# Regrouping of the sparse expert batches and re-placing their block schedule among the attention steps

A Trainium2 kernel in raw Bass, reviewed for correctness before it was run.

## The reference

~~~python
import numpy as np
import jax
import jax.numpy as jnp
def _softmax(x, axis=-1):
    return jax.nn.softmax(x, axis=axis)
def _gelu(x):
    return jax.nn.gelu(x, approximate=True)
def _silu(x):
    return jax.nn.silu(x)
def _sigmoid(x):
    return jax.nn.sigmoid(x)
def _layernorm(x, axis=-1, eps=1e-05):
    m = jnp.mean(x, axis=axis, keepdims=True)
    v = jnp.var(x, axis=axis, keepdims=True)
    return (x - m) / jnp.sqrt(v + eps)
def _scatter_add(tgt, idx, src, axis=0):
    return tgt.at[idx].add(src)
def _segment_sum(src, seg, n):
    return jax.ops.segment_sum(src, seg, n)
kernel_name = 'mk_seq_postln_d1_jaxref_r8_4de9b0'
def setup_inputs(seed: int=0):
    np.random.seed(seed)
    _w = jnp.asarray
    def _L0_attn_setup():
        import jax, jax.numpy as jnp
        import numpy as np
        B, N, DIM = (4, 128, 128)
        HEADS, DH = (16, 64)
        INNER = HEADS * DH
        PROJ_H = max(16, DH // 8)
        TOP_K = 32
        TEMP = 1.0
        SCALE = DH ** (-0.5)
        LN_EPS = 1e-05
        def _soma_gate(token_feat, ln_g, ln_b, w1, b1, w2, b2):
            mu = token_feat.mean(axis=-1, keepdims=True)
            var = token_feat.var(axis=-1, keepdims=True)
            H = (token_feat - mu) * jax.lax.rsqrt(var + LN_EPS) * ln_g + ln_b
            h = jax.nn.gelu(H @ w1.T + b1, approximate=False)
            scores = (h @ w2.T + b2)[..., 0]
            scores = scores / (TEMP + 1e-12)
            topk_vals, topk_idx = jax.lax.top_k(scores, TOP_K)
            b_idx = jnp.arange(scores.shape[0])[:, None]
            scores = jnp.full_like(scores, -1000000000.0).at[b_idx, topk_idx].set(topk_vals)
            return jax.nn.sigmoid(scores)
        key = jax.random.key(seed)
        ks = jax.random.split(key, 9)
        s = 0.02
        return {'x': jax.random.normal(ks[0], (B, N, DIM), dtype=jnp.float32), 'w_qkv': jax.random.normal(ks[1], (3 * INNER, DIM), dtype=jnp.float32) * s, 'w_out': jax.random.normal(ks[2], (DIM, INNER), dtype=jnp.float32) * s, 'b_out': jnp.zeros((DIM,), dtype=jnp.float32), 'ln_g': jnp.ones((DH,), dtype=jnp.float32), 'ln_b': jnp.zeros((DH,), dtype=jnp.float32), 'w1': jax.random.normal(ks[3], (PROJ_H, DH), dtype=jnp.float32) * s, 'b1': jnp.zeros((PROJ_H,), dtype=jnp.float32), 'w2': jax.random.normal(ks[4], (1, PROJ_H), dtype=jnp.float32) * s, 'b2': jnp.zeros((1,), dtype=jnp.float32)}
    _L0_attn_in = _L0_attn_setup()
    def _L0_ffn_setup():
        import jax, jax.numpy as jnp
        import numpy as np
        EMB = 128
        HEADS = 16
        SEQ = 256
        LATENT = 64
        N_EXP = 8
        TOP_K = 2
        EXP_DIM = 256
        BATCH = 2
        EPS = 1e-06
        def _rmsnorm(x, g):
            return x * jax.lax.rsqrt(jnp.mean(x * x, axis=-1, keepdims=True) + EPS) * g
        def _mla(h, Wq, Wdkv, Wuk, Wuv, Wo):
            B, S, D = h.shape
            hd = D // HEADS
            q = (h @ Wq).reshape(B, S, HEADS, hd)
            c = h @ Wdkv
            k = (c @ Wuk).reshape(B, S, HEADS, hd)
            v = (c @ Wuv).reshape(B, S, HEADS, hd)
            scores = jnp.einsum('bqhd,bkhd->bhqk', q, k) / jnp.sqrt(jnp.asarray(hd, h.dtype))
            causal = jnp.tril(jnp.ones((S, S), bool))
            scores = jnp.where(causal, scores, jnp.asarray(-1000000000.0, h.dtype))
            a = jax.nn.softmax(scores, axis=-1)
            out = jnp.einsum('bhqk,bkhd->bqhd', a, v).reshape(B, S, D)
            return out @ Wo
        def _moe(h, gate_w, w1, w2):
            B, S, D = h.shape
            t = h.reshape(B * S, D)
            logits = t @ gate_w
            top_v, top_i = jax.lax.top_k(logits, TOP_K)
            gates = jax.nn.softmax(top_v, axis=-1)
            T = t.shape[0]
            combine = jnp.zeros((T, N_EXP), t.dtype).at[jnp.arange(T)[:, None], top_i].add(gates)
            hid = jax.nn.silu(jnp.einsum('td,edh->teh', t, w1))
            ye = jnp.einsum('teh,ehd->ted', hid, w2)
            out = jnp.einsum('te,ted->td', combine, ye)
            return out.reshape(B, S, D)
        key = jax.random.key(seed)
        ks = jax.random.split(key, 12)
        s = 0.02
        return {'x': jax.random.normal(ks[0], (BATCH, SEQ, EMB), jnp.float32), 'g1': jnp.ones((EMB,), jnp.float32), 'Wq': jax.random.normal(ks[1], (EMB, EMB), jnp.float32) * s, 'Wdkv': jax.random.normal(ks[2], (EMB, LATENT), jnp.float32) * s, 'Wuk': jax.random.normal(ks[3], (LATENT, EMB), jnp.float32) * s, 'Wuv': jax.random.normal(ks[4], (LATENT, EMB), jnp.float32) * s, 'Wo': jax.random.normal(ks[5], (EMB, EMB), jnp.float32) * s, 'g2': jnp.ones((EMB,), jnp.float32), 'gate_w': jax.random.normal(ks[6], (EMB, N_EXP), jnp.float32) * s, 'w1': jax.random.normal(ks[7], (N_EXP, EMB, EXP_DIM), jnp.float32) * s, 'w2': jax.random.normal(ks[8], (N_EXP, EXP_DIM, EMB), jnp.float32) * s}
    _L0_ffn_in = _L0_ffn_setup()
    _d = {'L0_attn_x': _L0_attn_in['x'], 'L0_attn_w_qkv': _L0_attn_in['w_qkv'], 'L0_attn_w_out': _L0_attn_in['w_out'], 'L0_attn_b_out': _L0_attn_in['b_out'], 'L0_attn_ln_g': _L0_attn_in['ln_g'], 'L0_attn_ln_b': _L0_attn_in['ln_b'], 'L0_attn_w1': _L0_attn_in['w1'], 'L0_attn_b1': _L0_attn_in['b1'], 'L0_attn_w2': _L0_attn_in['w2'], 'L0_attn_b2': _L0_attn_in['b2'], 'L0_ffn_g1': _L0_ffn_in['g1'], 'L0_ffn_Wq': _L0_ffn_in['Wq'], 'L0_ffn_Wdkv': _L0_ffn_in['Wdkv'], 'L0_ffn_Wuk': _L0_ffn_in['Wuk'], 'L0_ffn_Wuv': _L0_ffn_in['Wuv'], 'L0_ffn_Wo': _L0_ffn_in['Wo'], 'L0_ffn_g2': _L0_ffn_in['g2'], 'L0_ffn_gate_w': _L0_ffn_in['gate_w'], 'L0_ffn_w1': _L0_ffn_in['w1'], 'L0_ffn_w2': _L0_ffn_in['w2']}
    _x0 = _d['L0_attn_x']
    _d['L0_attn_x'] = jax.random.normal(jax.random.fold_in(jax.random.key(seed), 1), (8, 512, 128), dtype=_x0.dtype)
    del _x0
    return _d
def reference(L0_attn_x, L0_attn_w_qkv, L0_attn_w_out, L0_attn_b_out, L0_attn_ln_g, L0_attn_ln_b, L0_attn_w1, L0_attn_b1, L0_attn_w2, L0_attn_b2, L0_ffn_g1, L0_ffn_Wq, L0_ffn_Wdkv, L0_ffn_Wuk, L0_ffn_Wuv, L0_ffn_Wo, L0_ffn_g2, L0_ffn_gate_w, L0_ffn_w1, L0_ffn_w2):
    def _L0_attn_ref(x, w_qkv, w_out, b_out, ln_g, ln_b, w1, b1, w2, b2):
        import jax, jax.numpy as jnp
        import numpy as np
        B, N, DIM = (4, 128, 128)
        HEADS, DH = (16, 64)
        INNER = HEADS * DH
        PROJ_H = max(16, DH // 8)
        TOP_K = 32
        TEMP = 1.0
        SCALE = DH ** (-0.5)
        LN_EPS = 1e-05
        def _soma_gate(token_feat, ln_g, ln_b, w1, b1, w2, b2):
            mu = token_feat.mean(axis=-1, keepdims=True)
            var = token_feat.var(axis=-1, keepdims=True)
            H = (token_feat - mu) * jax.lax.rsqrt(var + LN_EPS) * ln_g + ln_b
            h = jax.nn.gelu(H @ w1.T + b1, approximate=False)
            scores = (h @ w2.T + b2)[..., 0]
            scores = scores / (TEMP + 1e-12)
            topk_vals, topk_idx = jax.lax.top_k(scores, TOP_K)
            b_idx = jnp.arange(scores.shape[0])[:, None]
            scores = jnp.full_like(scores, -1000000000.0).at[b_idx, topk_idx].set(topk_vals)
            return jax.nn.sigmoid(scores)
        Bx, Nx, _ = x.shape
        qkv = x @ w_qkv.T
        q, k, v = jnp.split(qkv, 3, axis=-1)
        to_heads = lambda t: t.reshape(Bx, Nx, HEADS, DH).transpose(0, 2, 1, 3)
        q, k, v = (to_heads(q), to_heads(k), to_heads(v))
        dots = jnp.einsum('bhid,bhjd->bhij', q, k) * SCALE
        q_mean = q.mean(axis=1)
        gate = _soma_gate(q_mean, ln_g, ln_b, w1, b1, w2, b2)
        dots = dots * (gate[:, None, :, None] * gate[:, None, None, :])
        attn = jax.nn.softmax(dots, axis=-1)
        out = jnp.einsum('bhij,bhjd->bhid', attn, v)
        out = out.transpose(0, 2, 1, 3).reshape(Bx, Nx, INNER)
        return out @ w_out.T + b_out
    def _L0_ffn_ref(x, g1, Wq, Wdkv, Wuk, Wuv, Wo, g2, gate_w, w1, w2):
        import jax, jax.numpy as jnp
        import numpy as np
        EMB = 128
        HEADS = 16
        SEQ = 256
        LATENT = 64
        N_EXP = 8
        TOP_K = 2
        EXP_DIM = 256
        BATCH = 2
        EPS = 1e-06
        def _rmsnorm(x, g):
            return x * jax.lax.rsqrt(jnp.mean(x * x, axis=-1, keepdims=True) + EPS) * g
        def _mla(h, Wq, Wdkv, Wuk, Wuv, Wo):
            B, S, D = h.shape
            hd = D // HEADS
            q = (h @ Wq).reshape(B, S, HEADS, hd)
            c = h @ Wdkv
            k = (c @ Wuk).reshape(B, S, HEADS, hd)
            v = (c @ Wuv).reshape(B, S, HEADS, hd)
            scores = jnp.einsum('bqhd,bkhd->bhqk', q, k) / jnp.sqrt(jnp.asarray(hd, h.dtype))
            causal = jnp.tril(jnp.ones((S, S), bool))
            scores = jnp.where(causal, scores, jnp.asarray(-1000000000.0, h.dtype))
            a = jax.nn.softmax(scores, axis=-1)
            out = jnp.einsum('bhqk,bkhd->bqhd', a, v).reshape(B, S, D)
            return out @ Wo
        def _moe(h, gate_w, w1, w2):
            B, S, D = h.shape
            t = h.reshape(B * S, D)
            logits = t @ gate_w
            top_v, top_i = jax.lax.top_k(logits, TOP_K)
            gates = jax.nn.softmax(top_v, axis=-1)
            T = t.shape[0]
            combine = jnp.zeros((T, N_EXP), t.dtype).at[jnp.arange(T)[:, None], top_i].add(gates)
            hid = jax.nn.silu(jnp.einsum('td,edh->teh', t, w1))
            ye = jnp.einsum('teh,ehd->ted', hid, w2)
            out = jnp.einsum('te,ted->td', combine, ye)
            return out.reshape(B, S, D)
        x = x + _mla(_rmsnorm(x, g1), Wq, Wdkv, Wuk, Wuv, Wo)
        x = x + _moe(_rmsnorm(x, g2), gate_w, w1, w2)
        return x
    x = L0_attn_x
    x = _layernorm(x + _L0_attn_ref(x, L0_attn_w_qkv, L0_attn_w_out, L0_attn_b_out, L0_attn_ln_g, L0_attn_ln_b, L0_attn_w1, L0_attn_b1, L0_attn_w2, L0_attn_b2), axis=-1)
    x = _layernorm(x + _L0_ffn_ref(x, L0_ffn_g1, L0_ffn_Wq, L0_ffn_Wdkv, L0_ffn_Wuk, L0_ffn_Wuv, L0_ffn_Wo, L0_ffn_g2, L0_ffn_gate_w, L0_ffn_w1, L0_ffn_w2), axis=-1)
    return x
_drawn_inputs = setup_inputs
def setup_inputs(seed=0):
    import zlib
    import numpy as np
    out = dict(_drawn_inputs(seed))
    spreads = {'L0_attn_b_out': (0.0, 0.1),
     'L0_attn_ln_g': (1.0, 0.6),
     'L0_attn_ln_b': (0.0, 0.8),
     'L0_attn_b1': (0.0, 0.8),
     'L0_ffn_g1': (1.0, 0.6),
     'L0_ffn_g2': (1.0, 0.6)}
    factors = {'L0_attn_w_qkv': 8.0,
     'L0_attn_w_out': 8.0,
     'L0_attn_w1': 8.0,
     'L0_attn_w2': 8.0,
     'L0_ffn_Wq': 8.0,
     'L0_ffn_Wdkv': 8.0,
     'L0_ffn_Wuk': 8.0,
     'L0_ffn_Wuv': 8.0,
     'L0_ffn_Wo': 8.0,
     'L0_ffn_gate_w': 4.802,
     'L0_ffn_w1': 4.219,
     'L0_ffn_w2': 4.203}
    for name, (base, spread) in spreads.items():
        noise = np.random.default_rng([zlib.crc32(name.encode()), seed]).standard_normal(out[name].shape)
        drawn = base * np.exp(spread * noise) if base else spread * noise
        out[name] = jnp.asarray(drawn.astype(out[name].dtype))
    for name, factor in factors.items():
        out[name] = (out[name] * factor).astype(out[name].dtype)
    return out
~~~

## The kernel before

This version passed the check below.

Parts that the change does not touch are left out, as marked.

~~~python
from contextlib import ExitStack
import numpy as np
import concourse.bass as bass
from concourse import mybir
ALU = mybir.AluOpType
ACT = mybir.ActivationFunctionType
AX = mybir.AxisListType.X
F32 = mybir.dt.float32
F32R = mybir.dt.float32r
BF16 = mybir.dt.bfloat16
NEG_MAX = float(np.finfo(np.float32).min)
ds = bass.ds
B, T, D = 8, 512, 128
P = 128
C = T // P
NC = B * C
H, DH = 16, 64
INNER = H * DH
NI = INNER // P
HALF = T // 2
TOPK = 32
HB = P // TOPK
NH = B // HB
GH = 16
LN_EPS = 1e-5
RMS_EPS = 1e-6
MH, MD = 16, 8
LAT = 64
NG = MH // 4
R = 32
SHIFT = 3 * MD
NE, EH = 8, 256
BIG = -1e30
GROUPS = [(0, 1), (2, 3), (4, 5), (6,)]
DENSE = B - 1
GROUP_OF = {b: g for g, batches in enumerate(GROUPS) for b in batches}
CHUNKS = [C * len(batches) for batches in GROUPS]
BLOCKS = [2 * n + NE - 1 for n in CHUNKS]
UNIT = 4
GROUP_UNITS = [-(-n // UNIT) for n in BLOCKS]
SORTED = P * max(BLOCKS)
W_RING = 8
ROUND = 2.0 ** 23
ROUNDS_FROM = 6
WARM, IN_GATE, IN_SELECT, IN_SPREAD, IN_SOFTMAX, ROWS_EARLY = 7, 10, 5, 2, 5, 2
WEIGHTED = [slice(0, 10), slice(10, 16)]
class Chain:
    def __init__(self, eng, sem):
        self.eng, self.sem, self.n, self.base = eng, sem, 0, 0
    def __call__(self, ins):
        self.n += 1
        ins.then_inc(self.sem, 1)
        self.eng.wait_ge(self.sem, self.base + self.n)
def head_at(k):
    return 2 * (k % (H // 2)) + k // (H // 2)
def gated_attention(nc, keep, x, xT, wqkvT, woutT, b_out, ln_g, ln_b, w1gT, b1g, w2gT, b2g):
    X, ident, SR, delta = keep["X"], keep["ident"], keep["SR"], keep["delta"]
    ctx = ExitStack()
    with ctx:
        def sb(name, shape, dt=F32):
            return ctx.enter_context(nc.sbuf_tensor(name, shape, dt))
        def sem(name):
            return ctx.enter_context(nc.semaphore(name))
        XT, WQKV, Xg, Xc = (keep[n] for n in ("XT", "WQKV", "Xg", "Xc"))
        WOUT = keep["WOUT"]
        room = sb("room", [P, 8, T])
        Fc, sq = (room[:, 2 * i:2 * i + 2, :].rearrange("p k (a t) -> p (k a) t", a=2) for i in range(2))
        var, hid = room[:, 4, :], room[:, 5, :]
        wsum = sb("wsum", [P, 3, DH])
        wmean = sb("wmean", [P, 2])
        Wc = sb("Wc", [P, DH])
        w1raw = sb("w1raw", [P, 2 * GH])
        w1g = sb("w1g", [P, 2 * GH])
        gcol = sb("gcol", [P, 1])
        eps, spare = keep["eps"], sb("spare", [P, 1])
        bcol = sb("bcol", [P, 1])
        ones64 = sb("ones64", [P, 2 * GH])
        b1col = sb("b1col", [P, 1])
        cbias = sb("cbias", [P, 1])
        w2col = sb("w2col", [P, 1])
        w2sel = sb("w2sel", [P, B])
        b2col = sb("b2col", [B, 1])
        bout = sb("bout", [1, D])
        ones8 = sb("ones8", [1, B])
        WvT = XT[:, 0:INNER].rearrange("p (i d) -> p i d", d=D)
        Wvo = sb("Wvo", [P, D])
        selh = sb("selh", [B, NH, P], BF16)
        slotb = sb("slotb", [B, T], BF16)
        rcol = sb("rcol", [P, 1])
        iota32 = sb("iota32", [P, TOPK])
        scores, mask, pos, slot = (XT[0:B, T * i:T * i + T] for i in range(4, 8))
        gv, ones = room[0:B, 6, :], room[:, 7, :]
        cur = room[0:B, 2:4, :]
        top8 = sb("top8", [B, 8])
        slotT = sb("slotT", [P, B, C])
        gT = sb("gT", [P, B, C])
        GR = sb("GR", [P, NC, 2 * TOPK + 1])
        xm = sb("xm", [P, B])
        QK0 = XT[:, 0:2 * NI * P].rearrange("p (i t) -> p i t", t=P)
        WVO, VW0 = sb("WVO", [P, H, D]), XT[:, 2 * INNER:4 * INNER].rearrange("p (k d) -> p k d", d=D)
        S0 = room[:, 0, :].rearrange("p (h t) -> p h t", t=TOPK)
        BDT = room[:, 4:8, :].rearrange("p k (q t) -> p (k q) t", t=P)
        mx = sb("mx", [P, 5, H])
        base = keep["base"]
        base_all, base_in = keep["base_all"], keep["base_in"]
        bank = [ctx.enter_context(nc.psum_tensor(f"a{i}", [P, 512], F32)) for i in range(8)]
        ld_gate, ld_x, ld_w = sem("ld_gate"), sem("ld_x"), sem("ld_w")
        ld_xT = [sem(f"ld_xT{j}") for j in range(4)]
        ld_wq = [sem(f"ld_wq{k}") for k in range(2)]
        ones_ready, wc_only, ld_w1, w1_ready, xm_ready = (
            sem(n) for n in ("ones_ready", "wc_only", "ld_w1", "w1_ready", "xm_ready"))
        zeroed, consts = sem("zeroed"), sem("consts")
        wc_ready, cb_ps = sem("wc_ready"), sem("cb_ps")
        f_ps, f_sb, v_done, g_ps, std_ready, hpre, gelu, sc_ps = (
            sem(n) for n in ("f_ps", "f_sb", "v_done", "g_ps", "std_ready", "hpre", "gelu", "sc_ps"))
        sc_sb, sig, slot_ready, slotb_ready, slotT_ps, slotT_sb, sr_ps, gr_ready = (
            sem(n) for n in ("sc_sb", "sig", "slot_ready", "slotb_ready", "slotT_ps", "slotT_sb", "sr_ps", "gr_ready"))
        bdT_zero, masks = sem("bdT_zero"), sem("masks")
        wv_ps, wv_sb, wvo_ps, wvo_sb = (sem(n) for n in ("wv_ps", "wv_sb", "wvo_ps", "wvo_sb"))
        xs_ps, xg_sb, xs_sb, qk_ps, q_sb, k_sb, v_ps, v_sb, base_ps, base_sb = (
            sem(n) for n in ("xs_ps", "xg_sb", "xs_sb", "qk_ps", "q_sb", "k_sb", "v_ps", "v_sb", "base_ps", "base_sb"))
        base_out = keep["base_out"]
        s_ps, m_ready, s_shift, s_exp, em, bdT_ready, dl_ps = (
            sem(n) for n in ("s_ps", "m_ready", "s_shift", "s_exp", "em", "bdT_ready", "dl_ps"))
        ld_next = sem("ld_next")
        wqk_ps, w1_scaled = sem("wqk_ps"), sem("w1_scaled")
        dve_own, pool_own, act_own = sem("dve_own"), sem("pool_own"), sem("act_own")
        var_in, gate_in = (bank[6], bank[5]), (bank[2], bank[3])
        block = ctx.enter_context(nc.Block())
        @block.sync
        def _(sp):
            for k in range(2):
                half = slice(INNER // 2 * k, INNER // 2 * k + INNER // 2)
                sp.dma_start(WQKV[:, half], wqkvT[:, half]).then_inc(ld_wq[k], 16)
            for j in range(4):
                sp.dma_start(XT[:, 2 * T * j:2 * T * (j + 1)], xT[:, 2 * T * j:2 * T * (j + 1)]).then_inc(ld_xT[j], 16)
            sp.dma_start(WQKV[:, INNER:3 * INNER], wqkvT[:, INNER:3 * INNER]).then_inc(ld_w, 16)
            sp.dma_start(WOUT[:, :, :], woutT.rearrange("(c p) d -> p c d", p=P)).then_inc(ld_w, 16)
            sp.dma_start(X[:, :, :], x).then_inc(ld_x, 16)
            sp.dma_start(bout[:, :], b_out).then_inc(ld_w, 16)
            for tile, src in keep["loads"]:
                sp.dma_start(tile, src).then_inc(ld_next, 16)
            sp.wait_ge(ld_next, 16 * len(keep["loads"]))
            for n in range(NH):
                rows = slice(HB * n, HB * n + HB)
                sp.wait_ge(base_sb, n + 1)
                sp.dma_start(keep["rows"][rows, :], base[:, n, :]).then_inc(base_out[n], 16)
                if n == 0:
                    sp.wait_ge(base_out[0], 16)
# ... lines 150 to 358 left out
        def _(act):
            A = nc.scalar.activation
# ... lines 361 to 433 left out
        def _(dve):
            V_ = nc.vector
# ... lines 436 to 472 left out
            dve.wait_ge(slotT_ps, 1)
            V_.tensor_copy(slotT[:, :, :], bank[1][:, 0:B * C].rearrange("p (c b) -> p b c", b=B))
            V_.tensor_copy(gT[:, :, :], bank[1][:, 64:64 + B * C].rearrange("p (c b) -> p b c", b=B)
                           ).then_inc(slotT_sb, 1)
            dve.wait_ge(slotT_sb, 1)
            for n in range(NH):
                half = slice(NC // 2 * n, NC // 2 * n + NC // 2)
                s3, g3 = (tile[:, :, :].rearrange("p b c -> p (b c)")[:, half].unsqueeze(2).broadcast_to(
                    [P, NC // 2, TOPK]) for tile in (slotT, gT))
                i3 = iota32[:, :].unsqueeze(1).broadcast_to([P, NC // 2, TOPK])
                V_.memset(GR[:, half, 2 * TOPK:], 1.0 / T)
                own(V_.tensor_tensor(GR[:, half, TOPK:2 * TOPK], s3, i3, ALU.is_equal))
                V_.tensor_tensor(GR[:, half, 0:TOPK], GR[:, half, TOPK:2 * TOPK], g3, ALU.mult).then_inc(gr_ready, 1)
            def centred(n):
                v = bank[4 + n][:, 0:HB * (2 * TOPK + 1)].rearrange("p (b k) -> p b k", b=HB)
                return V_.tensor_tensor(Xc[:, P * n:P * n + P].rearrange("p (b k) -> p b k", b=HB),
                                        v[:, :, TOPK:2 * TOPK],
                                        xm[:, HB * n:HB * n + HB].unsqueeze(2).broadcast_to([P, HB, TOPK]), ALU.subtract)
            dve.wait_ge(xs_ps, 1)
            v = bank[4][:, 0:HB * (2 * TOPK + 1)].rearrange("p (b k) -> p b k", b=HB)
            V_.tensor_copy(Xg[:, 0:P].rearrange("p (b k) -> p b k", b=HB), v[:, :, 0:TOPK]).then_inc(xg_sb, 1)
            own(V_.tensor_copy(xm[:, 0:HB], v[:, :, 2 * TOPK]))
            centred(0).then_inc(xs_sb, 1)
            dve.wait_ge(sr_ps, 1)
            for n in range(NH):
                V_.tensor_scalar(SR[:, n, :], bank[6 + n][:, :], rcol[:, :], None, ALU.is_equal)
            for g in range(2):
                dve.wait_ge(qk_ps, 2 * g + 1)
                V_.tensor_scalar(QK0[:, 4 * g:4 * g + 4, :], bank[g][:, :].rearrange("p (k t) -> p k t", k=4),
                                 DH ** -0.5, None, ALU.mult).then_inc(q_sb, 1)
            m, e_, total, r, u = (mx[:, k, :] for k in range(5))
            for odd in range(2):
                heads = slice(NI * odd, NI * odd + NI)
                src = bank[2 * odd][:, 0:NI * TOPK].rearrange("p (k t) -> p k t", t=TOPK)
                dve.wait_ge(s_ps, odd + 1)
                own(V_.tensor_reduce(m[:, heads], src, AX, ALU.max))
                V_.tensor_scalar(m[:, heads], m[:, heads], 0.0, None, ALU.max).then_inc(m_ready, 1)
                dve.wait_ge(m_ready, odd + 1)
                V_.tensor_tensor(S0[:, heads, :], src, m[:, heads].unsqueeze(2).broadcast_to([P, NI, TOPK]),
                                 ALU.subtract).then_inc(s_shift, 1)
            dve.wait_ge(bdT_zero, 1)
            for odd in range(2):
                heads = slice(NI * odd, NI * odd + NI)
                dve.wait_ge(em, odd + 1)
                dve.wait_ge(s_exp, odd + 1)
                last = V_.tensor_reduce(total[:, heads], S0[:, heads, :], AX, ALU.add)
            own(last)
            V_.tensor_tensor(S0, S0, e_.unsqueeze(2).broadcast_to([P, H, TOPK]), ALU.subtract)
            own(V_.scalar_tensor_tensor(out=total, in0=e_, scalar=float(T - TOPK), in1=total, op0=ALU.mult,
                                        op1=ALU.add))
            own(V_.reciprocal(r, total))
            for heads in WEIGHTED:
                own(V_.tensor_tensor(S0[:, heads, :], S0[:, heads, :], r[:, heads].unsqueeze(2).broadcast_to(
                    [P, heads.stop - heads.start, TOPK]), ALU.mult))
                for a in range(HB):
                    rows = slice(TOPK * a, TOPK * a + TOPK)
                    last = V_.transpose(BDT[rows, heads, rows], S0[rows, heads, :])
                last.then_inc(bdT_ready, 1)
            dve.wait_ge(base_in[0], 16)
            for b in range(ROWS_EARLY):
                ts = slice(C * b, C * b + C)
                V_.tensor_tensor(X[:, ts, :], X[:, ts, :], base_all[:, b, :].unsqueeze(1).broadcast_to([P, C, D]),
                                 ALU.add)
            dve.wait_ge(xm_ready, 1)
            centred(1)
            dve.wait_ge(dl_ps, 1)
            V_.tensor_copy(delta[:, 0, :], bank[1][:, 0:D])
SCORES = [(cs, p) for cs in ((0, 1), (2,), (3,)) for p in (0, 1)]
WEIGHTS = [(kcs, p) for kcs in ((0,), (1,), (2, 3)) for p in (1, 0)]
SCORE_STEPS, WEIGHT_STEPS = len(SCORES), len(WEIGHTS)
SLOTS = NG * WEIGHT_STEPS
AHEAD = 10
IN_SLOT = {"weight": 0.05, "score": 0.25, "maximum": 0.25, "unit": 0.95}
GATE_AT, SUM_AT, ADD_AT = 1.2, 0.91, 2.22
UNITS = (14.5, 1.0, 4)
SELECT_AT = (1.7, 5.0, 5.7, 6.21)
VALUE_AT = (4.0, 6.7, 7.5, 7.5)
OF_GROUP = {"keys": -12.05, "queries": -13.2, "shift": -4.1, "again": -3.35, "values": -5.6}
OF_BATCH = {
    ("next", 0): -38.2, ("nextT", 0): -31.5, ("qkv", 0): -29.6, ("parts", 0): -29.59, ("qkv", 1): -29.6,
    ("parts", 1): -29.59, ("qkv", 2): -27.3, ("parts", 2): -27.29, ("qkv", 3): -26.6, ("parts", 3): -26.59,
    ("turn", 0): 8.6, ("turn", 1): 14.6, ("turn", 2): 23.95, ("turn", 3): 26.95, ("attnT", 0): 29.65,
    ("project", 0): 30.8, ("statistics", 0): 30.96, ("moments", 0): 31.4, ("root", 0): 31.61, ("scale", 0): 32.6,
    ("residuals", 0): 38.76, ("tokensT", 0): 35.7, ("logits", 0): 36.9, ("rank", 0): 36.95,
    ("compare", 0): 37.75, ("combine", 0): 40.31,
}
OF_SECOND = {
    ("next", 0): -30.85, ("nextT", 0): -23.15, ("qkv", 0): -21.8, ("parts", 0): -21.59, ("qkv", 1): -20.6,
    ("parts", 1): -20.59, ("qkv", 2): -19.65, ("parts", 2): -19.29, ("qkv", 3): -18.25, ("parts", 3): -18.59,
}
OF_LAST = {
    ("turn", 0): 10.4, ("turn", 1): 14.6, ("turn", 2): 20.6, ("turn", 3): 27.6, ("attnT", 0): 29.9,
    ("project", 0): 30.95, ("statistics", 0): 31.61, ("moments", 0): 31.7, ("root", 0): 31.91, ("scale", 0): 32.25,
    ("residuals", 0): 30.61, ("tokensT", 0): 35.6, ("logits", 0): 36.9, ("rank", 0): 36.95,
    ("compare", 0): 36.97, ("combine", 0): 42.46, ("norm", 0): 65.0, ("norm root", 0): 67.26,
    ("result", 0): 68.1,
}
NORMAL = {"apply": 0.0, "deviations": 1.0, "variances": 1.8, "first root": 1.81, "offset": 3.0, "normalize": 3.01}
EARLY = {0: -41.35, 1: -21.75}
NORMALIZE_EARLY = {0: 9.5, 1: -1.0}
NORMAL_FROM = {2: 2.7, 3: 13.7, 4: 22.7, 5: 52.7, 6: 57.7, 7: 94.7}
OTHER_HALF = {
    ("half parts", 0): -40.25, ("half parts", 1): -40.15, ("half parts", 2): -10.2, ("half parts", 3): -8.2,
    ("half parts", 4): -6.6, ("half parts", 5): -4.2, ("half scores", 0): 5.9, ("half scores", 1): 6.5,
    ("half exponentials", 0): 7.1, ("half sums", 0): 8.5, ("half weights", 0): 10.2, ("half turned", 0): 10.5,
    ("half turned", 1): 13.5, ("half outputs", 0): 17.5, ("half outputs", 1): 18.5, ("half delta", 0): 19.5,
}
UNREAD_AT = [
    -40.11, -40.1, -37.69, -36.7, -34.98, -34.9, -33.39, -32.2, -30.99, -30.0, -24.7, -23.98, -20.98, -16.2, -13.06,
    -9.2, -7.19, -7.06, -5.2, -1.2, -1.19, -0.7, -0.2, -0.19, 0.02, 0.02, 1.02, 3.02, 4.02, 4.3, 5.52, 6.02, 7.02,
    7.02, 9.02, 9.02, 11.94, 12.02, 13.02, 14.02, 15.02, 15.02, 16.02, 18.02, 19.02, 22.02, 23.52, 24.94, 25.02,
    27.02, 28.02, 31.02, 31.52, 31.52, 32.02, 36.02, 37.02, 37.52, 39.02, 44.94, 56.02, 67.8, 91.94, 162.8, 164.02
]
OFFSET_EARLY = -8.9
ROWS_FROM, ROWS_PITCH = -11.5, 1.5
BLOCKS_FROM = {0: (73.0, 1.9), 1: (121.0, 1.9), 2: (169.0, 1.0), 3: (195.0, 0.7)}
COUNT_AT, SLOTS_AT, GATES_AT = 38.2, 38.4, 41.0
SPREAD_FROM, SPREAD_PITCH = 38.7, 0.45
COLLECT_AFTER, COLLECT_PITCH = 2.0, 0.45
AFTER_COLLECT = {"mix": 1.5, "norm": 1.9, "norm root": 2.3, "result": 3.3}
IN_TURN = ("rest", "count", "turned", "pair", "blocks down", "apply", "half parts", "half scores", "half outputs", "half delta", "turn", "attnT", "project", "tokensT", "logits", "again", "keys", "queries", "nextT", "qkv", "hidden",
           "down")
BANKS = 3
def expert_units(lead):
    units = []
    for e in range(NE):
        upto = 2 * NE if e == NE - 2 else min(2 * NE, 2 * e + lead)
        units += [("hidden", k) for k in range(sum(u[0] == "hidden" for u in units), upto)] + [("down", e)]
    return units
def group_steps(put):
    for g, batches in enumerate(GROUPS):
        ended = SLOTS * batches[-1]
        begin, pitch = BLOCKS_FROM[g]
        units = GROUP_UNITS[g]
        put(ended + COUNT_AT, "count", g, 0)
        put(ended + SLOTS_AT, "slots", g, 0)
        put(ended + GATES_AT, "gates", g, 0)
        for j in range(2 * CHUNKS[g]):
            put(ended + SPREAD_FROM + SPREAD_PITCH * j, "spread", g, j)
        for u in range(units):
            load = begin - 3.0 + 0.5 * u if u < 2 else begin + pitch * (4 * u - 4.85)
            put(load, "weights in", g, u)
            put(load + 0.01, "fetch", g, u)
            turn = begin - 1.0 if u == 0 else begin + pitch * (4 * u - 2)
            put(turn, "turned", g, u)
            put(turn + 0.3, "tokens", g, u)
            for v in range(2):
                at = begin + pitch * (4 * u + v)
                put(at, "pair", g, 2 * u + v)
                put(at + 0.35, "pair tanh", g, 2 * u + v)
                put(at + 0.75, "pair gate", g, 2 * u + v)
            down = begin + pitch * (4 * u + 3)
            put(down, "blocks down", g, u)
            put(down + 0.6, "save", g, u)
            put(down + 0.65, "store", g, u)
        at = begin + pitch * (4 * units - 1) + COLLECT_AFTER
        for b in batches:
            for j in range(2 * C):
                put(at + COLLECT_PITCH * j, "collect", b, j)
            at += COLLECT_PITCH * 2 * C
            for what, later in AFTER_COLLECT.items():
                put(at + later, what, b, 0)
            at += AFTER_COLLECT["mix"]
def steps_in_order():
    steps = []
    def put(place, what, b, n):
        steps.append((place, what, b, n))
    for b in range(B):
        first = SLOTS * b
        for n in range(NG * SCORE_STEPS):
            slot = first + n - AHEAD
            put(slot + IN_SLOT["score"], "score", b, n)
            put(slot + IN_SLOT["maximum"], "maximum", b, n)
        for n in range(SLOTS):
            put(first + n + IN_SLOT["weight"], "weight", b, n)
        for g in range(NG):
            for kc in range(C):
                put(first + WEIGHT_STEPS * g + SELECT_AT[kc], "select", b, C * g + kc)
                put(first + WEIGHT_STEPS * g + VALUE_AT[kc], "value", b, C * g + kc)
            put(first + WEIGHT_STEPS * g + VALUE_AT[-1], "heads", b, g)
            for what, at in OF_GROUP.items():
                put(first + WEIGHT_STEPS * g + at, what, b, g)
        begin, pitch, lead = UNITS
        for i, (what, n) in enumerate(expert_units(lead) if b == DENSE else []):
            slot = first + SLOTS + begin + pitch * i
            put(slot + pitch * IN_SLOT["unit"], what, b, n)
            if what == "hidden":
                put(slot + pitch * GATE_AT, "gate", b, n)
            else:
                put(slot + pitch * SUM_AT, "sum", b, n)
                put(slot + pitch * ADD_AT, "add", b, n)
                if (b, n) == (B - 1, NE - 1):
                    put(slot + pitch * IN_SLOT["unit"], "rest", b, n)
        own = OF_LAST if b == B - 1 else OF_SECOND if b == 1 else {}
        for (what, n), at in (OF_BATCH | own).items():
            put(first + at, what, b, n)
        if b >= ROWS_EARLY:
            put(ROWS_FROM + ROWS_PITCH * (b - ROWS_EARLY), "rows", b, 0)
        for what, at in NORMAL.items():
            if what == "normalize" and b in EARLY:
                put(NORMALIZE_EARLY[b], what, b, 0)
            elif what == "offset" and b == 1:
                put(OFFSET_EARLY, what, b, 0)
            else:
                put((EARLY[b] if b in EARLY else NORMAL_FROM[b]) + at, what, b, 0)
    group_steps(put)
    for (what, n), at in OTHER_HALF.items():
        put(at, what, 0, n)
    for i, at in enumerate(UNREAD_AT):
        put(at, "unread", 0, i)
    return [step for place, *step in sorted(steps, key=lambda step: step[0])]
def causal_attention_and_experts(nc, keep, out):
    X, ident, identb, maskb = keep["X"], keep["ident"], keep["identb"], keep["maskb"]
    qs, ks, mhalf, SR, delta = (keep[n] for n in ("qs", "ks", "mhalf", "SR", "delta"))
    wqkv, wo, va, late = (keep[n] for n in ("wqkv", "wo", "va", "late"))
    WOUT, QK1, V1, S1, BDT1, OT1 = (keep[n] for n in ("WOUT", "QK1", "V1", "S1", "BDT1", "OT1"))
    w1, wexp2, wgate, g2c = (keep[n] for n in ("w1", "wexp2", "wgate", "g2c"))
    chosen, onesb, below, starts = (keep[n] for n in ("chosen", "onesb", "below", "starts"))
    ctx = ExitStack()
    with ctx:
        def sb(name, shape, dt=F32):
            return ctx.enter_context(nc.sbuf_tensor(name, shape, dt))
        def sem(name):
            return ctx.enter_context(nc.semaphore(name))
        st1, mv1 = sb("st1", [P, 2, C, 6]), sb("mv1", [P, 2, C, 2])
        ve1, rs1 = sb("ve1", [P, 2, 2, C]), sb("rs1", [P, 4, 2, C])
        both, spare = sb("both", [P, C]), sb("spare2", [P, C])
        spare3 = sb("spare3", [P, 1])
        rv1, off1 = sb("rv1", [P, 2, C]), sb("off1", [P, 4, C])
        xr = sb("xr", [P, C, D])
        xrT = sb("xrT", [P, T])
# ... lines 704 to 726 left out
        slot = sb("slot", [P, max(CHUNKS), 2])
        index = sb("index", [P, len(GROUPS), max(CHUNKS), 2], mybir.dt.int32)
        gates = sb("gates", [P, len(GROUPS), max(CHUNKS), 2])
        totals = sb("totals", [P, 5, NE])
        ones_e = sb("ones_e", [P, NE])
        owner = sb("owner", [1, max(BLOCKS), NE])
        owners = sb("owners", [1, max(BLOCKS)])
        block_of = sb("block_of", [1, len(GROUPS), max(BLOCKS) + 1], mybir.dt.int32)
        mh = sb("mh", [P, 5, H])
        ms2, r2 = sb("ms2", [P, C]), sb("r2", [P, C])
# ... lines 737 to 745 left out
        psS = ctx.enter_context(nc.psum_tensor("psS", [P, 2, 512], F32))
        psW = ctx.enter_context(nc.psum_tensor("psW", [P, 2, 512], F32))
        psV = ctx.enter_context(nc.psum_tensor("psV", [P, 512], F32))
        turns = [ctx.enter_context(nc.psum_tensor(f"turn{k}", [P, 512], F32)) for k in range(BANKS)]
# ... lines 750 to 771 left out
        def scores_in(b, n):
            return psW if b == 0 and n < AHEAD and n % 2 else psS
        def scores_used(b, n):
            return n - 1 if b == 0 and n < AHEAD else NG * SCORE_STEPS * b + n
        def wait(eng, name, count):
            if count > 0:
                eng.wait_ge(s[name], count)
        units_before = [sum(GROUP_UNITS[:g]) for g in range(len(GROUPS) + 1)]
        blocks_before = [sum(BLOCKS[:g]) for g in range(len(GROUPS) + 1)]
        moves_before = [2 * sum(CHUNKS[:g]) for g in range(len(GROUPS) + 1)]
        unit_at = [(g, u) for g, n in enumerate(GROUP_UNITS) for u in range(n)]
        hidden_at = [step for step in order if step[0] in ("pair", "hidden")]
        hidden_no = {step: i for i, step in enumerate(hidden_at)}
        def used_by(i):
            what, at, n = hidden_at[i]
            return ("blocks down", at, n // 2) if what == "pair" else ("down", at, n // 2)
        def hid_of(b, n, k):
            return hid[:, hidden_no[("hidden", b, 2 * n + k)] % 4, :]
        def t_chunks(b):
            first = C * GROUPS[GROUP_OF[b]].index(b) if b in GROUP_OF else 0
            return slice(first, first + C)
        def in_unit(g, u):
# ... lines 794 to 796 left out
        def ring_w1(j):
            k = j % W_RING
            return prob[:, 2, k, 0:EH] if k < 4 else ring[:, k - 4, 0:EH]
        def ring_w2(j):
            k = j % W_RING
            return prob[:, 3, k, 0:EH] if k < 4 else ring[:, k - 4, EH:2 * EH]
        out_v = out.rearrange("b (c p) d -> p (b c) d", p=P)
        block = ctx.enter_context(nc.Block())
        @block.sync
        def _(sp):
# ... lines 807 to 815 left out
            for what, b, n in order:
                if what == "weights in":
# ... lines 818 to 822 left out
                    for i in range(UNIT * n, UNIT * n + in_unit(b, n)):
                        j = blocks_before[b] + i
                        if j >= W_RING:
                            of = next(h for h in range(len(GROUPS)) if j - W_RING < blocks_before[h + 1])
                            wait_full(sp, "blocks down", of, (j - W_RING - blocks_before[of]) // UNIT)
                        e = sp.value_load(block_of[0:1, b, i:i + 1], min_val=0, max_val=NE - 1)
# ... lines 829 to 853 left out
        def _(pool):
            own = Chain(pool, s["own_pool"])
            for what, b, n in order:
# ... lines 857 to 871 left out
                elif what == "next":
                    pool.wait_ge(s["x_ready"], b + 1 if b > 1 else 1)
                    pool.wait_ge(s["rs1_ready"], b + 1)
                    if b:
# ... lines 876 to 889 left out
                elif what == "scale":
                    pool.wait_ge(s["r2_ready"], b + 1)
                    wait(pool, "spread_in", 16 * moves_before[GROUP_OF.get(b, len(GROUPS))])
                    pool.tensor_tensor(t[:, t_chunks(b), :], x2[:, :, :], r2[:, :].unsqueeze(2).broadcast_to([P, C, D]),
                                       ALU.mult).then_inc(s["t_ready"], 1)
# ... lines 895 to 905 left out
                elif what == "collect":
                    g = GROUP_OF[b]
                    c, j = divmod(n, 2)
                    k = C * GROUPS[g].index(b) + c
                    if n == 0:
                        for r in range(2):
# ... lines 912 to 922 left out
                elif what == "add" and n < NE - 2:
                    if n == 0:
                        pool.wait_ge(s["both_ready"], b + 1)
                    else:
                        pool.wait_ge(s["prod_used"], n)
                    wait_free(pool, "down", b, n)
# ... lines 929 to 934 left out
        def _(pe):
            mm, tr = nc.tensor.matmul, nc.tensor.transpose
            for place, step in enumerate(order):
# ... lines 938 to 956 left out
                elif what == "half parts":
                    if n < 4:
                        for k in range(4):
                            at = P * (4 * n + k)
                            last = mm(into[:, P * k:P * k + P], WQKV[:, at:at + P], Xg[:, P:2 * P], start=True, stop=True)
                    else:
                        last = mm(into[:, :], Xc[:, P:2 * P], WQKV[:, 512 * n:512 * n + 512], start=True, stop=True)
                    last.then_inc(is_full(*step), 1)
# ... lines 965 to 1000 left out
                elif what == "qkv":
                    if b == 0 and n == 0:
                        pe.wait_ge(s["xrT_first"], 1)
                    elif n == (0 if b else C // 2):
                        wait_free(pe, "nextT", b, 0)
                    mm(into[:, 0:3 * D], xrT[:, P * n:P * n + P], wqkv[:, :], start=True,
                       stop=True).then_inc(is_full(*step), 1)
                elif what in ("keys", "queries", "again"):
                    stack = ks if what == "keys" else qs
                    if what == "again":
                        pe.wait_ge(s["shift_ready"], NG * b + n + 1)
# ... lines 1012 to 1053 left out
                elif what == "count":
                    pe.wait_ge(s["picked_ready"], GROUPS[b][-1] + 1)
                    many = CHUNKS[b]
                    mm(into[:, 0:NE * (many + 1)], below[:, :], chosen[b][:, :, :].rearrange("p c e -> p (c e)"),
# ... lines 1058 to 1093 left out
                elif what == "down":
                    for k in range(2):
                        wait_free(pe, "hidden", b, 2 * n + k)
                    for c in range(C // 2 if (b, n) == (B - 1, NE - 1) else C):
                        for k in range(2):
                            last = mm(into[:, D * c:D * c + D], hid_of(b, n, k)[:, P * c:P * c + P],
# ... lines 1100 to 1153 left out
        def _(act):
            A = nc.scalar.activation
            for what, b, n in order:
# ... lines 1157 to 1168 left out
                elif what == "half parts":
                    wait_full(act, what, 0, n)
                    if n < 4:
                        A(QK1[:, 4 * n:4 * n + 4, :], bank(what, 0, n)[:, :].rearrange("p (k t) -> p k t", k=4), ACT.Copy,
                          scale=DH ** -0.5 if n < 2 else 1.0).then_inc(is_free(what, 0, n), 1)
                    else:
                        A(V1[:, 512 * (n - 4):512 * (n - 4) + 512], bank(what, 0, n)[:, :],
                          ACT.Copy).then_inc(is_free(what, 0, n), 1)
# ... lines 1177 to 1267 left out
                elif what == "result":
                    act.wait_ge(s["off3_ready"], b + 1)
                    wait(act, "out_done", 16 * b)
                    for c in range(C if b < B - 1 else 1):
                        last = A(outb[:, c, :], X[:, C * b + c, :], ACT.Identity, bias=off3[:, c:c + 1],
                                 scale=rs3[:, c:c + 1])
# ... lines 1274 to 1281 left out
                elif what == "weight":
# ... lines 1283 to 1286 left out
                    if len(kcs) == 2:
                        into = prob[:, kcs[0]:kcs[0] + 2, 2 * p:2 * p + 2, HALF:T].rearrange("p k j t -> p j k t")
                        src = psW[:, :, :].rearrange("p j (k t) -> p j k t", k=2)
                    else:
                        into = prob[:, kcs[0], 2 * p:2 * p + 2, P * kcs[0]:T]
                        src = psW[:, :, 0:T - P * kcs[0]]
                    A(into, src, ACT.Exp).then_inc(s["exp_ready"], 1)
        @block.vector
        def _(dve):
            V = nc.vector
            own = Chain(dve, s["own_dve"])
            own(V.memset(ones_e[:, :], 1.0))
            for what, b, n in order:
# ... lines 1300 to 1425 left out
                elif what == "combine":
# ... lines 1427 to 1430 left out
                    own(V.reciprocal(wrec[:, :], wsum[:, :]))
                    into = comb[:, :, :] if b == DENSE else shares[:, GROUP_OF[b] % 2, t_chunks(b), :]
                    V.scalar_tensor_tensor(out=into, in0=picked[:, :, :], scalar=0.5,
                                           in1=wrec[:, :].unsqueeze(2).broadcast_to([P, C, NE]), op0=ALU.mult,
# ... lines 1435 to 1462 left out
                elif what == "gates":
                    many = CHUNKS[b]
                    dve.wait_ge(s["comb_ready"], GROUPS[b][-1] + 1)
                    for j in range(2):
                        own(V.tensor_tensor(mv_t[:, 0:many, :], at_t[:, 0:many, :],
# ... lines 1468 to 1479 left out
                elif what == "mix":
# ... lines 1481 to 1483 left out
                    for j in range(2):
                        for c in range(C):
                            k = C * GROUPS[g].index(b) + c
                            last = V.scalar_tensor_tensor(out=X[:, C * b + c, :], in0=back[:, c, j, :],
                                                          scalar=gates[:, g, k, j:j + 1], in1=X[:, C * b + c, :],
# ... lines 1489 to 1528 left out
                elif what == "norm":
                    if b == DENSE:
                        dve.wait_ge(s["prod_used"], NE)
                    else:
                        dve.wait_ge(s["mixed"], b + 1)
                    for c in range(C // 2 if b == B - 1 else 0, C):
                        last = V.bn_stats(st3[:, c, :], X[:, C * b + c, :])
                    last.then_inc(s["st3_ready"], 1)
# ... lines 1537 to 1558 left out
INPUTS = ["x", "xT", "wqkvT", "woutT", "b_out", "ln_g", "ln_b", "w1gT", "b1g", "w2gT", "b2g"]
def program(nc, ins, out):
    with ExitStack() as ctx:
        def sb(name, shape, dt=F32):
            return ctx.enter_context(nc.sbuf_tensor(name, shape, dt))
        keep = {
# ... lines 1565 to 1579 left out
            "zero_ready": ctx.enter_context(nc.semaphore("zero_ready")),
            "cleared": ctx.enter_context(nc.semaphore("cleared")),
# ... lines 1582 to 1589 left out
            "base_out": [ctx.enter_context(nc.semaphore(f"base_out{n}")) for n in range(NH)],
            "base_in": [ctx.enter_context(nc.semaphore(f"base_in{n}")) for n in range(NH)],
# ... lines 1592 to 1607 left out
        keep["rows"] = nc.dram_tensor("base_rows", (B, D), F32, kind="Internal").ap()
# ... lines 1609 to 1615 left out
        for name in ("sorted", "results"):
            keep[name] = [nc.dram_tensor(f"{name}{k}", (SORTED, D), F32, kind="Internal").ap() for k in range(2)]
        gated_attention(nc, keep, *(ins[k] for k in INPUTS))
        causal_attention_and_experts(nc, keep, out)
def kernel(**inputs):
# ... lines 1621 to 1624 left out
    laid = {
# ... lines 1626 to 1630 left out
        "ln_g": np.tile(a["attn_ln_g"], 2).reshape(P, 1),
        "ln_b": np.tile(a["attn_ln_b"], 2).reshape(P, 1),
        "w1gT": a["attn_w1"].T,
        "b1g": np.tile(a["attn_b1"], B).reshape(P, 1),
        "w2gT": np.tile(a["attn_w2"][0], B).reshape(P, 1),
# ... lines 1636 to 1649 left out
    for name, v in laid.items():
        arrays[f"in_{name}"] = v = np.ascontiguousarray(v)
        ins[name] = nc.dram_tensor(f"in_{name}", v.shape, mybir.dt.from_np(v.dtype), kind="ExternalInput").ap()
    out = nc.dram_tensor("out", tokens.shape, F32, kind="ExternalOutput").ap()
# ... lines 1654 to 1657 left out
~~~

## The change

The seven batches that go through the sorted, block-wise expert path are now handled one batch per group instead of in pairs. Each group has 4 token chunks, 15 blocks and 4 units, so expert work can start as soon as one batch's routing is known and the group-sized buffers shrink. The groups run at a steady 24-slot period beside the attention of later batches, at 1.5 slots per sub-step. The last group is packed more tightly behind the end of attention.

~~~diff
--- before.py
+++ after.py
@@ -30,9 +30,9 @@
 R = 32
 SHIFT = 3 * MD
 NE, EH = 8, 256
 BIG = -1e30
-GROUPS = [(0, 1), (2, 3), (4, 5), (6,)]
+GROUPS = [(b,) for b in range(B - 1)]
 DENSE = B - 1
 GROUP_OF = {b: g for g, batches in enumerate(GROUPS) for b in batches}
 CHUNKS = [C * len(batches) for batches in GROUPS]
 BLOCKS = [2 * n + NE - 1 for n in CHUNKS]
@@ -584,9 +584,9 @@
     27.02, 28.02, 31.02, 31.52, 31.52, 32.02, 36.02, 37.02, 37.52, 39.02, 44.94, 56.02, 67.8, 91.94, 162.8, 164.02
 ]
 OFFSET_EARLY = -8.9
 ROWS_FROM, ROWS_PITCH = -11.5, 1.5
-BLOCKS_FROM = {0: (73.0, 1.9), 1: (121.0, 1.9), 2: (169.0, 1.0), 3: (195.0, 0.7)}
+BLOCKS_FROM = {b: (49.0 + 24.0 * b, 1.5) if b < B - 2 else (193.5, 0.7) for b in range(B - 1)}
 COUNT_AT, SLOTS_AT, GATES_AT = 38.2, 38.4, 41.0
 SPREAD_FROM, SPREAD_PITCH = 38.7, 0.45
 COLLECT_AFTER, COLLECT_PITCH = 2.0, 0.45
 AFTER_COLLECT = {"mix": 1.5, "norm": 1.9, "norm root": 2.3, "result": 3.3}
~~~

## The check

The check is the build for the chip, then a run in the instruction-level simulator with its race detector on. The run must end, and the outputs must be finite and agree with the reference within bounds. The ways it can end:

A. it passes
B. a data race: two accesses to the same memory (SBUF, PSUM or DRAM) that nothing orders, a PSUM bank conflict among them
C. a semaphore race: a wait that different increments can meet, or an increment or clear that is not ordered with a wait and can change what the wait sees
D. deadlock or hang: instructions wait on each other for ever, whether the build finds the cycle, the simulator stops, or the run times out
E. NaN or inf turns up in an output or on the way
F. wrong values: finite, but they differ from the reference by more than the check allows
G. a read of memory that was never written or still holds another tile's data, or an access out of bounds
H. the build refuses the kernel: no space, an operand or instruction that the hardware rules do not allow, or a check of the builder such as low-precision accumulation
I. the chip stops the program with an error

## The review, before the run

**Sizes.** `CHUNKS` becomes 4 everywhere, `BLOCKS` 15, `GROUP_UNITS` 4 and `SORTED` 1920. One batch gives 1024 assignments: 8 blocks' worth, plus at most 7 more because blocks can be partial, so 15 is enough. `index`, `gates`, `block_of` and `owner` take their sizes from these lists. The old group `(6,)` already ran with these numbers. Safe as far as shown.

**`t` reuse.** Every batch now writes chunks 0..3. `wait(pool, "spread_in", 16 * moves_before[...])` makes batch b+1 wait for all spreads up to group b. Those spreads depend on routing, so the earlier reads of `t` are finished too. Scale b+1 stands at 24b+56.6, after the spreads at 24b+38.7 to 41.85. Safe.

**`sorted` and `results`, two copies each.** Collect g starts at 24g+73.5 and spread g+2 at 24g+86.7. The first store of g+2 stands at 24g+102.15, after mix g at 24g+78.6. The order of the old program is kept.

**`shares`, `back`, `outb`.** Combine precedes gates (40.31 against 41.0). Collect, mix and result of consecutive batches are 24 slots apart up to batch 5, and 12.5 from batch 5 to batch 6. Safe.

**Weight ring.** Group g+1 unit 1 loads blocks 19..22 (relative to group g), so it waits for blocks 11..14, at the latest down unit 3 of group g. The load stands at begin+21.5 and that down step at begin+22.5, so SP now waits for a later step. Nothing that down step needs appears among the SP steps in between; fetch 0 of the next group is already issued. No cycle here.

**Turn banks.** This place deserves the least trust. Each `IN_TURN` step appears to take the next of `BANKS = 3` and must wait for the reader of the step three before it. Take 48+24g as zero; the group begins at 1:
- pair 1 at 2.5, gate 3.25, third successor 4.0: fine.
- down 0 at 5.5, save 6.1, successor 6.8: fine.
- pair 3 at 8.5, gate 9.25, successor 10: fine.
- down 1 at 11.5, save 12.1, successor 12.9: fine.
- pair 5 at 14.5, gate 15.25, successor 16: fine.
- down 2 at 17.5, save 18.1, successor 18.4: fine.
- pair 7 at 20.5, gate 21.25, successor 21.4: fine.
- down 3 at 23.5, save 24.1. Keys and turn 2 follow at 23.95, then turned 0 of the next group at 24.0. That step takes down 3's bank, before the save in the order.

For g = 0 the places are down 71.5, keys and turn 71.95, turned 72.0, weight 72.05, save 72.1. On PE the turned step must wait for the save. PE reaches the weight matmul of 72.05 only afterwards. ACT has the exponential of 72.05 (`A(into, src, ACT.Exp)`) before anything at 72.1.

If ACT does the save, ACT waits for PE's weight, PE waits for ACT's save, and neither moves. The Trainium skill's "Trainium Architecture — The Big Picture" gives each engine its own instruction stream, so ACT cannot skip ahead. If DVE does the save, no DVE step appears between 72.0 and 72.1, and the chain resolves.

The save's code is left out. ACT already takes `half parts` and `result`, while DVE appears to carry maxima, ranking and mixing, so a copy on ACT is somewhat the likelier choice. The old boundaries never had this: groups 0 and 1 ended at 116.7 and 164.7, with their successors' turned steps at 120 and 168.

**The end.** Group 6 begins at 193.5 with pitch 0.7, after the last weight at 191.05. Every third successor there comes after its release.

**Semaphores, numerics.** Counts come from the prefix sums `units_before`, `blocks_before` and `moves_before`, and unit parities stay even. Routing and arithmetic per token are unchanged. A hidden alias whose last use falls between places 46 and 70 would be a race.

Chances: A 38, B 6, C 2, D 46, E 1, F 2, G 2, H 2, I 1.

Forecast: D.

## The result

The version deadlocked.

~~~text
DeadlockException: Deadlock detected!
simulate(): machine quiescent with 14 timeline(s) still parked — deadlock:
  core 0 I-10614: parked on SemWait { wait: SyncWait { sync_type: semaphore, id: 179, ant_name: Some("s_ps"), wait_mode: sem_ge_imm, wait_value: Some(83), wait_reg: None }, receive_overhead_ns: 7 }
  core 0 I-10615: parked on DeviceAcquire { device: Engine { engine: DVE, component: WAIT_STAGE }, role: OTHER, parts: DeviceParts { mask: 65535, mode: 0 } }
  core 0 I-10617: parked on DeviceAcquire { device: Engine { engine: DVE, component: WAIT_STAGE }, role: OTHER, parts: DeviceParts { mask: 65535, mode: 0 } }
  core 0 I-10618: parked on DeviceAcquire { device: Engine { engine: DVE, component: WAIT_STAGE }, role: OTHER, parts: DeviceParts { mask: 65535, mode: 0 } }
  core 0 I-10620: parked on DeviceAcquire { device: Engine { engine: DVE, component: WAIT_STAGE }, role: OTHER, parts: DeviceParts { mask: 65535, mode: 0 } }
  core 0 I-1126: parked on SemWait { wait: SyncWait { sync_type: semaphore, id: 223, ant_name: Some("free0"), wait_mode: sem_ge_imm, wait_value: Some(41), wait_reg: None }, receive_overhead_ns: 0 }
  core 0 I-12487: parked on DeviceAcquire { device: Engine { engine: DVE, component: WAIT_STAGE }, role: OTHER, parts: DeviceParts { mask: 65535, mode: 0 } }
  core 0 I-12488: parked on DeviceAcquire { device: Engine { engine: DVE, component: WAIT_STAGE }, role: OTHER, parts: DeviceParts { mask: 65535, mode: 0 } }
  core 0 I-12489: parked on DeviceAcquire { device: Engine { engine: DVE, component: WAIT_STAGE }, role: OTHER, parts: DeviceParts { mask: 65535, mode: 0 } }
  core 0 I-12490: parked on DeviceAcquire { device: Engine { engine: DVE, component: WAIT_STAGE }, role: OTHER, parts: DeviceParts { mask: 65535, mode: 0 } }
  core 0 I-2848: parked on SemWait { wait: SyncWait { sync_type: semaphore, id: 229, ant_name: Some("saved_out1"), wait_mode: sem_ge_imm, wait_value: Some(32), wait_reg: None }, receive_overhead_ns: 8 }
  core 0 I-5215: parked on SemWait { wait: SyncWait { sync_type: semaphore, id: 223, ant_name: Some("free0"), wait_mode: sem_ge_imm, wait_value: Some(41), wait_reg: None }, receive_overhead_ns: 12 }
  core 0 I-8694: parked on SemWait { wait: SyncWait { sync_type: semaphore, id: 182, ant_name: Some("st_ps"), wait_mode: sem_ge_imm, wait_value: Some(73), wait_reg: None }, receive_overhead_ns: 8 }
  core 0 I-8696: parked on DeviceAcquire { device: Engine { engine: Activation, component: WAIT_STAGE }, role: OTHER, parts: DeviceParts { mask: 65535, mode: 0 } }
  Core 0: PE waits for ACT, ACT waits for PE.
[cut]
~~~

## The repair

A later version passed the same check. Against the failing version:

~~~diff
--- before.py
+++ after.py
@@ -617,20 +617,20 @@
             put(turn, "turned", g, u)
             put(turn + 0.3, "tokens", g, u)
             for v in range(2):
                 at = begin + pitch * (4 * u + v)
                 put(at, "pair", g, 2 * u + v)
                 put(at + 0.35, "pair tanh", g, 2 * u + v)
                 put(at + 0.75, "pair gate", g, 2 * u + v)
             down = begin + pitch * (4 * u + 3)
             put(down, "blocks down", g, u)
-            put(down + 0.6, "save", g, u)
-            put(down + 0.65, "store", g, u)
+            put(down + 0.35, "save", g, u)
+            put(down + 0.4, "store", g, u)
         at = begin + pitch * (4 * units - 1) + COLLECT_AFTER
         for b in batches:
             for j in range(2 * C):
                 put(at + COLLECT_PITCH * j, "collect", b, j)
             at += COLLECT_PITCH * 2 * C
             for what, later in AFTER_COLLECT.items():
                 put(at + later, what, b, 0)
             at += AFTER_COLLECT["mix"]
 def steps_in_order():
~~~

## Why

The fault is an ordering cycle between PE and ACT at the seam between two groups. It comes from the new line `BLOCKS_FROM = {b: (49.0 + 24.0 * b, 1.5) if b < B - 2 else (193.5, 0.7) for b in range(B - 1)}` together with the unchanged `put(down + 0.6, "save", g, u)`.

Each engine walks the sorted `order` in one stream. For group 0, `begin` is 49, so its last down projection (unit 3) stands at 49 + 1.5 × 15 = 71.5 and its save at 72.1. Group 1 begins at 73, and its first `turned` stands at `begin - 1.0` = 72.0.

The steps in `IN_TURN` share `BANKS = 3` banks. The assignment code is left out; taking the banks in rotation fits the message. Steps placed before 71.5:

- `keys`, `queries`, `again`: 42
- `apply`: 7
- the half steps: 11
- `turn`: 10
- `attnT`, `project`, `tokensT`, `logits`: 8
- `nextT`: 5
- `qkv`: 20
- `count`: 2
- `turned`: 4
- `pair`: 8
- earlier `blocks down`: 3

The sum is 120, so the last down step of group 0 is the 41st use of bank 0. Two more steps follow at 71.95, the `keys` of batch 3 and the `turn` of batch 2. Then `turned` of group 1 takes bank 0 again and needs its 41st release. Two parked waits on `free0` show this value, 41; one of them fits this step.

In code order:

- PE: down 71.5, `keys` and `turn` 71.95, `turned` 72.0 (waits for `free0` ≥ 41), first weight step of batch 3 at 72.05.
- ACT: exponential of that weight step at 72.05 (`A(into, src, ACT.Exp)`), then save at 72.1, which releases the bank.

With 24 weight steps a batch, the first of batch 3 is number 73, and the tool shows a wait on `st_ps` with value 73. ACT waits for a matmul that PE has placed behind `turned`. PE waits at `turned` for a save that ACT has placed behind the exponential. The tool says the same: "PE waits for ACT, ACT waits for PE."

The other waits fit as followers. `s_ps` 83 is 3 × 24 + 11, the score step at 72.25. `saved_out1` fits a store that never happened.

The repair line that removes the cycle is `put(down + 0.35, "save", g, u)`. The save moves to 71.85, before the exponential at 72.05. What ACT then needs there from PE is the down step at 71.5, which precedes `turned` in PE's stream. The bank is released and PE goes on. This is a cure, since the cyclic order itself is gone, and the later version passed.

`put(down + 0.4, "store", g, u)` keeps the store just behind its save. A store left at `down + 0.65` would still follow the save, so it does not look needed for the cycle (not run alone). The earlier places for the saves of units 0 to 2 do not look needed either (not run alone).

By the same arithmetic the seams after groups 1 to 4 had the same order at 24-slot steps. The run stopped at the first, so these are not run. The seam after group 5 differs: its save was at 192.1 and the next `turned` at 192.5.

The body of `save`, and which parked instruction number belongs to PE, are not shown. That ACT does the save is inferred from the tool's last printed line and the matching counts.

## On a chip

It would hang on a chip too (not run): the Trainium skill's "Trainium Architecture — The Big Picture" gives each engine its own instruction stream, synchronised with the others only through semaphores, and "Debugging Trainium Hangs" names unsatisfiable waits as a cause of hangs. Here both waits depend on instructions that stand later in the other engine's stream.

## The review in hindsight

The forecast was D, and the cycle it described is the one that occurred. The deciding step was comparing places across the seam: "That step takes down 3's bank, before the save in the order", followed by finding the weight step at 72.05 between `turned` at 72.0 and the save at 72.1. The message confirms this with `free0` 41 and `st_ps` 73.

What stayed open was which engine does the save. Its code is left out, and the review stated both outcomes and leaned to ACT.

For group 0, one figure in the turn-bank list is slightly off, without effect. "pair 3 at 8.5, gate 9.25, successor 10" skips the `apply` at 57.7 that `NORMAL_FROM` gives batch 6. In group 0 that step is the third successor, at 9.7. It still comes after the gate.

## What to carry to other kernels

When work is placed on several in-order engines by one sorted list, and the steps share a small rotation of banks, check every bank's release against the step that takes the bank next. If the release stands later in the list, look for any step between them on the releasing engine that needs the waiting engine, directly or through a third one. After a change of pitch or period, do this first at the seams between groups, where the last step of one group meets the first of the next. Where the banks are taken in rotation and each use has one release, counting the shared steps up to the seam gives the bank and the semaphore value, which can be compared with a deadlock message.
